# Macaron layer: FP4-grid gated FFN, selective-scan mixer, second gated FFN

A Trainium2 kernel in raw Bass, and a series of changes to it. Each change is traced through the code, then its result is given.

The kernel runs a gated feed-forward stage, a Mamba-style mixer and a second feed-forward stage, each written as one program per engine. The feed-forward programs step over pairs of 128-token tiles through `span`, which unrolls the first and last steps and puts the middle into a `Fori` loop whose body holds eight steps. The mixer runs 64 slots per batch, 16 for each of four channel chunks: the tensor engine replicates inputs into `ps_du`, the vector engine scans into the ring `w`, gpsimd multiplies the ring entries, and `sum_quad` sums four entries at a time into `ps_y`. The finished chunk of `ps_y` is gated into `u`, which the "O" jobs project to the output. Each engine works through its own queue, and counted semaphores such as `scan_done`, `hc_done`, `y_made` and `yg_done` order the engines against each other.

## The inputs

The reference program's inputs, by name, type and shape:

~~~text
L0_attn_hidden_states: float32 [8, 1024, 256]
L0_attn_norm_w: float32 [256]
L0_attn_norm_b: float32 [256]
L0_attn_in_proj_w: float32 [256, 1024]
L0_attn_conv_w: float32 [512, 4]
L0_attn_conv_b: float32 [512]
L0_attn_x_proj_w: float32 [512, 96]
L0_attn_dt_proj_w: float32 [64, 512]
L0_attn_dt_proj_b: float32 [512]
L0_attn_A_log: float32 [512, 16]
L0_attn_D_param: float32 [512]
L0_attn_out_proj_w: float32 [512, 256]
L0_ffn_w_gate: float32 [704, 256]
L0_ffn_w_up: float32 [704, 256]
L0_ffn_w_down: float32 [256, 704]
~~~

## The kernel

This version passes the check below. Parts that the changes do not touch are left out, as marked.

~~~python
from contextlib import ExitStack
import concourse.bass as bass
from concourse import mybir
ALU = mybir.AluOpType
ACT = mybir.ActivationFunctionType
AX_X = mybir.AxisListType.X
F32 = mybir.dt.float32
BF16 = mybir.dt.bfloat16
P = 128
EPS = 1e-5
QBLOCK = 16
BELOW_ONE = 1.0 - 2.0**-23
KNEE = 2.0**22 * 77.0 / 64.0
ROOT = (0.17 * 2.0**22) ** 0.5
def span(eng, step, first, last, body, base):
    lo = body
    rounds = (last - body - lo) // body
    for i in range(first, lo):
        step(i, base + i)
    with eng.Fori(0, rounds) as it:
        for j in range(body):
            step(lo + j, it * body + (base + lo + j))
    for i in range(lo + rounds * body, last):
        step(i, base + i)
def blocks(ap):
    return ap.rearrange("p (n b) -> p n b", b=QBLOCK)
def spread(ap):
    return ap.unsqueeze(2).to_broadcast([ap.shape[0], ap.shape[1], QBLOCK])
class Alloc:
    def __init__(self, nc, ctx, prefix, at=None):
        self.nc, self.ctx, self.prefix, self.at = nc, ctx, prefix, at
    def sb(self, name, shape, dt=F32):
        if self.at is not None:
            size = 2 if dt == BF16 else 4
            for n in shape[1:]:
                size *= n
            t = self.nc.alloc_sbuf_tensor_at(self.prefix + name, shape, dt, offset=self.at)
            self.at += -(-size // 32) * 32
            return t
        return self.ctx.enter_context(self.nc.sbuf_tensor(self.prefix + name, shape, dt))
    def ps(self, name, shape, dt=F32):
        return self.ctx.enter_context(self.nc.psum_tensor(self.prefix + "ps_" + name, shape, dt))
    def sem(self, name):
        return self.nc.alloc_semaphore(name=self.prefix + name)
CHUNKS = 4
SLOTS = 16
NCH = 8
NST = 16
TAPS = 4
RANK = 64
QT = 256
RING = 8
class MixerConstants:
    def __init__(self, a, D, DI, XP):
        KD = D // P
        self.w_in = a.sb("w_in", [P, KD, 2 * DI])
        self.w_x = a.sb("w_x", [P, CHUNKS, XP])
        self.w_dt = a.sb("w_dt", [RANK, DI])
        self.w_out = a.sb("w_out", [P, CHUNKS, D])
        self.cw = a.sb("conv_w", [P, CHUNKS, TAPS])
        self.cb = a.sb("conv_b", [P, CHUNKS])
        self.dtb = a.sb("dt_b", [P, CHUNKS])
        self.dpar = a.sb("d_param", [P, CHUNKS])
        self.nw = a.sb("norm_w", [P, KD])
        self.nb = a.sb("norm_b", [P, KD])
        self.aneg = a.sb("a_neg", [P, DI // NCH])
        self.conv_diag = a.sb("conv_diag", [P, CHUNKS, TAPS, P])
        self.d_diag = a.sb("d_diag", [P, CHUNKS, P])
        self.sel = a.sb("sel", [P, 4, P], BF16)
        self.sel_bc = a.sb("sel_bc", [P, 2, P])
        self.red = a.sb("red", [P, 4, 4, NCH])
        self.mhalf = a.sb("minus_half", [P, 2])
        self.one_eps = a.sb("one_and_eps", [P, 2])
        self.eps_sq = a.sb("eps_squared", [P, 2])
        self.minus = a.sb("minus_one", [P, 2])
        self.zeros = a.sb("zeros", [P, CHUNKS, TAPS - 1])
class Preparation:
    PARTS = ((0, 4), (4, 8), (8, 11))
    def __init__(self, nc, ctx, psum, ident, wgu, wd, wgu_out, wd_out, stored, const, weights, params, at):
# ... lines 80 to 83 left out
        F, D = self.w_gate.shape
# ... lines 85 to 119 left out
        self.mixer_loads = 16 * (6 + 3 * CHUNKS + 2 * (D // P))
    def rows(self, w, lo, hi):
        return w[lo:hi, :].rearrange("(s p) d -> p s d", p=min(P, hi - lo))
    def sync(self, sp, j):
        if j == -5:
            g = (self.F // P) * P
            half = self.F - g
            second = self.raw[1][:, :].rearrange("p (s d) -> p s d", d=self.D)
            sp.dma_start(second[:, 0:1, :], self.rows(self.w_gate, 512, g)).then_inc(self.loaded[1], 16)
            sp.dma_start(second[0:half, 1:2, :], self.rows(self.w_gate, g, self.F)).then_inc(self.loaded[1], 16)
            sp.dma_start(second[half:P, 1:2, :], self.rows(self.w_up, 0, P - half)).then_inc(self.loaded[1], 16)
            sp.dma_start(second[:, 2:4, :], self.rows(self.w_up, P - half, 3 * P - half)).then_inc(self.loaded[1], 16)
        if j == 0:
            const, p = self.const, self.params
            loads = [(const.w_in[:, :, :], p["in_proj_w"].rearrange("(k p) n -> p k n", p=P)),
                     (const.w_x[:, :, :], p["x_proj_w"].rearrange("(c p) n -> p c n", p=P)),
                     (const.w_dt[:, :], p["dt_proj_w"]),
                     (const.w_out[:, :, :], p["out_proj_w"].rearrange("(c p) n -> p c n", p=P)),
                     (const.cw[:, :, :], p["conv_w"].rearrange("(c p) j -> p c j", p=P)),
                     (self.alog[:, :], p["A_log"].rearrange("(g d) n -> g (d n)", d=NCH))]
            vectors = [(const.cb, p["conv_b"]), (const.dtb, p["dt_proj_b"]), (const.dpar, p["D_param"]),
                       (const.nw, p["norm_w"]), (const.nb, p["norm_b"])]
            for to, of in loads:
                sp.dma_start(to, of).then_inc(self.mixer_loaded, 16)
            for to, of in vectors:
                for k in range(to.shape[1]):
                    sp.dma_start(to[:, k:k + 1], of[k * P:(k + 1) * P].rearrange("(p a) -> p a", a=1))\
                      .then_inc(self.mixer_loaded, 16)
    def scalar_loads(self, act):
        half = P - (self.F - (self.F // P) * P)
# ... lines 150 to 159 left out
    def block_scales(self, dve, w):
        V = self.nc.vector
        m, s, r = self.amax[w], self.scale[w], self.recip[w]
        dve.wait_ge(self.loaded[w], 64 if w == 1 else 16)
        self.dve_then(dve, V.tensor_reduce(m[:, :], blocks(self.raw[w][:, :]), AX_X, ALU.max,
                                           apply_absolute_value=True))
        self.dve_then(dve, V.tensor_scalar(s[:, :], m[:, :], 1.0 / 6.0, 1e-12, ALU.mult, ALU.max))
        self.dve_then(dve, V.reciprocal(r[:, :], s[:, :]))
        V.tensor_scalar(r[:, :], r[:, :], BELOW_ONE, None, ALU.mult).then_inc(self.scales_done, 1)
    def to_grid(self, dve, w):
        V = self.nc.vector
# ... lines 171 to 176 left out
    def vector(self, dve, j, point):
        at = (j, point)
        if at == (-3, 0):
            self.block_scales(dve, 0)
        elif at == (-2, 0):
            self.block_scales(dve, 1)
            self.block_scales(dve, 2)
            self.to_grid(dve, 0)
        elif at == (-1, 0):
            self.to_grid(dve, 1)
        elif at == (-1, 1):
            self.to_grid(dve, 2)
            self.block_scales(dve, 3)
        elif at == (0, 1):
            self.to_grid(dve, 3)
        elif at == (2, 0):
            dve.wait_ge(self.ident_done, 1)
            self.nc.vector.tensor_reduce(self.red8[:, :], self.ident[:, :].rearrange("p (n d) -> p d n", d=NCH),
                                         AX_X, ALU.add).then_inc(self.red8_done, 1)
    def pool_then(self, pool, ins):
        self.const_steps += 1
        ins.then_inc(self.const_step, 1)
        pool.wait_ge(self.const_step, self.const_steps)
    def divide(self, pool, w):
        pool.wait_ge(self.scales_done, w + 1)
        self.nc.gpsimd.tensor_tensor(blocks(self.xn[w][:, :]), blocks(self.raw[w][:, :]), spread(self.recip[w][:, :]),
                                     ALU.mult).then_inc(self.divided, 1)
    def gpsimd(self, pool, j):
        G, const, ident = self.nc.gpsimd, self.const, self.ident
        if j == -4:
            G.memset(ident[:, :], 0.0).then_inc(self.ident_zero, 1)
            pool.wait_ge(self.ident_zero, 1)
            G.affine_select(out=ident[:, :], in_=ident[:, :], compare_op=ALU.not_equal, fill=1.0,
                            base=0, pattern=[[-1, P]], channel_multiplier=1).then_inc(self.ident_done, 1)
            G.memset(const.mhalf[:, :], -0.5)
            G.memset(const.one_eps[:, :], 1.0 + EPS)
            G.memset(const.eps_sq[:, :], EPS * EPS)
            G.memset(const.minus[:, :], -1.0)
            G.memset(const.zeros[:, :, :], 0.0)
            G.memset(const.sel_bc[:, :, :], 0.0)
            G.memset(const.red[:, :, :, :], 0.0)
            self.pool_then(pool, G.memset(const.sel[:, :, :], 0.0))
        elif j == -3:
            self.divide(pool, 0)
        elif j == -2:
            self.divide(pool, 1)
            self.divide(pool, 2)
        elif j == 0:
            self.divide(pool, 3)
        elif 1 <= j <= 4:
            v = const.sel[:, j - 1, :].rearrange("p (n d) -> p n d", d=NCH)
            for s in range(3):
                self.pool_then(pool, G.affine_select(out=v, in_=v, compare_op=ALU.not_equal, fill=1.0,
                                                     base=-(32 * s + 8 * (j - 1)), pattern=[[0, NST], [-1, NCH]],
                                                     channel_multiplier=1))
        elif 5 <= j <= 6:
            v = const.sel_bc[:, j - 5, :].rearrange("p (n d) -> p n d", d=NCH)
            self.pool_then(pool, G.affine_select(out=v, in_=v, compare_op=ALU.not_equal, fill=1.0,
                                                 base=-(RANK + NST * (j - 5)), pattern=[[-1, NST], [0, NCH]],
                                                 channel_multiplier=1))
        elif j == 7:
            pool.wait_ge(self.red8_done, 1)
            for i in range(4):
                G.tensor_copy(const.red[:, i, i, :], self.red8[:, :])
# ... lines 241 to 252 left out
    def tensor(self, pe, j, point):
        at = (j, point)
        if at == (-1, 0):
            pe.wait_ge(self.ident_done, 1)
            self.turn_part(pe, 0)
            self.turn_part(pe, 1)
        elif at == (0, 1):
            self.turn_part(pe, 2)
        elif at == (1, 0):
            pe.wait_ge(self.quantised, 4)
            pe.wait_ge(self.kept, 6)
            for n in range(3):
                to = self.psum[:, self.bank_of(6 + n), :]
                for i in range(2):
                    k = 2 * n + i
                    c = min(P, self.F - k * P)
                    for s in range(self.ND):
                        col = (i * self.ND + s) * P
                        ins = self.nc.tensor.transpose(to[0:c, col:col + P],
                                                       self.raw[3][:, s * self.F + k * P:s * self.F + k * P + c],
                                                       self.ident[:, :])
                ins.then_inc(self.turned, 1)
        elif at == (3, 0):
            pe.wait_ge(self.alog_sorted, 1)
            pe.wait_ge(self.kept, 9)
            n = self.DI // NCH
            self.nc.tensor.transpose(self.psum[:, 0, 0:n], self.alog_nd[:, :], self.ident[0:n, 0:n])\
                .then_inc(self.alog_turned, 1)
# ... lines 281 to 340 left out
class FfnSignals:
    def __init__(self, a):
# ... lines 343 to 373 left out
        self.hmagic_done = a.sem("hmagic_done")
        self.hround_done = a.sem("hround_done")
        self.hq_done = a.sem("hq_done")
        self.h_turned = a.sem("h_turned")
        self.hT_kept = a.sem("hT_kept")
        self.down_done = a.sem("down_done")
        self.y_done = a.sem("y_done")
        self.y_stored = [a.sem(f"y_stored{r}") for r in range(4)]
        self.y_stats_done = a.sem("y_stats_done")
        self.y_mv_done = a.sem("y_mv_done")
        self.y_var_scaled = a.sem("y_var_scaled")
        self.y_var_done = a.sem("y_var_done")
        self.y_rstd_done = a.sem("y_rstd_done")
# ... lines 387 to 390 left out
class Programs:
    def __init__(self, sync, vector, gpsimd, scalar, tensor):
        self.sync, self.vector, self.gpsimd, self.scalar, self.tensor = sync, vector, gpsimd, scalar, tensor
FIRST, REST = "first", "rest"
def bank(psum, first, count=1):
    return psum[:, first:first + count, :].rearrange("p a b -> p (a b)")
def ffn(nc, ctx, psum, call, sig, src, dst, ident, wgu, wd,
        at, late_at=None, prep=None, stored=None, wgu_in=None, wd_in=None, dst_normed=None, const=None, ahead=None):
    T, D = src.shape[0] // (2 * P), src.shape[1]
    F = wgu.shape[2] // 2
    NX, NH = D // QBLOCK, F // QBLOCK
    KX, KH = D // P, -(-F // P)
    LASTK = F - (KH - 1) * P
# ... lines 404 to 440 left out
    LATE = 0 if dst_normed is None else 2
# ... lines 442 to 445 left out
    LAST = (KH - 1) * P
    V = nc.vector
    def units(j, *points):
        return [ahead.units[j, p] for p in points if (j, p) in ahead.units] if ahead is not None else []
    def on(j, i, off):
        return j + off >= 0 and (not isinstance(i, int) or j + off < T)
# ... lines 452 to 455 left out
    def sync(sp, part):
        def pair(dram, t):
            return dram[bass.ds(t * (2 * P), 2 * P), :].rearrange("(t p) d -> p t d", p=P)
        def step(j, i):
            if prep is not None:
                prep.sync(sp, j)
            for k in units(j, 0, 1, 2, 3, 4):
                ahead.sync(sp, k, sig.yn_stored)
            if on(j, i, -2):
                sp.wait_ge(sig.y_done, i * 2 - 2)
            if on(j, i, 6):
                sp.dma_start(x[:, (j + 6) % 8, :, :], pair(src, i + (6 - base))).then_inc(sig.x_loaded[(j + 6) % 8], 16)
            if on(j, i, -2):
                sp.dma_start(pair(dst, i - (base + 2)), y[:, (j - 2) % 4, :, :]).then_inc(sig.y_stored[(j - 2) % 4], 16)
            if dst_normed is not None and on(j, i, -5):
                sp.wait_ge(sig.yn_done, i - 4)
                sp.dma_start(pair(dst_normed, i - (base + 5)), yn[:, (j - 5) % 2, :, :])                  .then_inc(sig.yn_stored[(j - 5) % 2], 16)
        if part == FIRST:
            step(-6, base - 6)
            step(-5, base - 5)
            if wgu_in is not None:
                sp.dma_start(wgu[:, :, :], wgu_in).then_inc(sig.w_loaded, 16)
                sp.dma_start(wd[:, :, :], wd_in).then_inc(sig.w_loaded, 16)
            for j in range(-4, 0):
                step(j, base + j)
            return
        span(sp, step, 0, T + 2 + LATE * 3 // 2, 8, base)
        for r in range(4):
            sp.wait_ge(sig.y_stored[r], 16 * (T // 4) * (call + 1))
        if ahead is not None:
            ahead.sync_end(sp)
        if dst_normed is not None:
            for r in range(2):
                sp.wait_ge(sig.yn_stored[r], 16 * (T // 2))
        if stored is not None:
            sp.wait_ge(stored, 32)
    def vector(dve, part):
        if part == FIRST:
# ... lines 494 to 496 left out
        def gated(t, j, i):
            dve.wait_ge(sig.silu_done, i * 2 + (t + 1))
            if t == 0 and on(j, i, -2):
                dve.wait_ge(sig.hn_done, i - 1)
            V.tensor_tensor(h[:, j % 2, t * F:(t + 1) * F], sg[:, t, :], psG[:, F:2 * F], ALU.mult)\
             .then_inc(sig.h_done, 1)
        def result(t, j, i):
            dve.wait_ge(sig.down_done, i * 2 + (t - 3))
            if t == 0 and on(j, i, -6):
                dve.wait_ge(sig.y_stored[(j - 2) % 4], store_count(i - 6, j - 6, 4))
                if dst_normed is not None:
                    dve.wait_ge(sig.yn_done, i - 5)
            V.scalar_tensor_tensor(y[:, (j - 2) % 4, t, :], psD[t], 0.5, x[:, (j - 2) % 8, t, :],
                                   ALU.mult, ALU.add).then_inc(sig.y_done, 1)
        def step(j, i):
            X1, X2, S, H, L, Y = (on(j, i, off) for off in (1, 2, 4, 0, -1, -2))
            s2, l2 = j % 2, (j - 1) % 2
            if prep is not None:
                prep.vector(dve, j, 0)
            if H:
                gated(0, j, i)
# ... lines 518 to 524 left out
            if X1:
                dve.wait_ge(sig.xk_done, i + 2)
                if S:
                    dve.wait_ge(sig.stats_done, i + 5)
                    if on(j, i, 2):
                        dve.wait_ge(sig.shift_done, i + 3)
                V.scalar_tensor_tensor(xt[:, :], xk[:, :], KNEE, xt[:, :], ALU.add, ALU.add).then_inc(sig.xmagic_done, 1)
            if S:
                if not X1:
# ... lines 534 to 583 left out
            A = dst_normed is not None and on(j, i, -3)
# ... lines 585 to 607 left out
    def gpsimd(pool, part):
        G = nc.gpsimd
        def step(j, i):
# ... lines 611 to 637 left out
            if on(j, i, 0):
# ... lines 639 to 641 left out
                G.tensor_tensor(blocks(hn[:, j % 2, :]), blocks(h[:, j % 2, :]), spread(hr[:, :]),
                                ALU.mult).then_inc(sig.hn_done, 1)
            if dst_normed is not None and on(j, i, -3):
                pool.wait_ge(sig.y_mv_done, i - 2)
                if on(j, i, -4):
                    pool.wait_ge(sig.yn_done, i - 3)
                G.tensor_tensor(yvar[:, :], ymv[:, :, 1], const.one_eps[:, :], ALU.mult).then_inc(sig.y_var_scaled, 1)
                pool.wait_ge(sig.y_var_scaled, i - 2)
                G.tensor_tensor(yvar[:, :], yvar[:, :], const.eps_sq[:, :], ALU.add).then_inc(sig.y_var_done, 1)
                pool.wait_ge(sig.y_var_done, i - 2)
                G.tensor_tensor(yrstd[:, :], yvar[:, :], const.mhalf[:, :], ALU.pow).then_inc(sig.y_rstd_done, 1)
                pool.wait_ge(sig.y_rstd_done, i - 2)
                G.tensor_tensor(yshift[:, :], ymv[:, :, 0], yrstd[:, :], ALU.mult).then_inc(sig.y_mean_scaled, 1)
                pool.wait_ge(sig.y_mean_scaled, i - 2)
                G.tensor_tensor(yshift[:, :], yshift[:, :], const.minus[:, :], ALU.mult).then_inc(sig.y_shift_done, 1)
            if ahead is not None:
                ahead.pool(pool, j)
        if part == FIRST:
            pool.wait_ge(sig.const_set, call + 1)
            for j in range(-4, 0):
                step(j, base + j)
            return
        span(pool, step, 0, T + 1 + LATE, 8, base)
    def scalar(act, part):
        A = nc.scalar
        def keep_h(t, j, i):
            act.wait_ge(sig.h_turned, i * 2 + (t - 3))
            if on(j, i, -3):
                act.wait_ge(sig.down_done, i * 2 + (t - 5))
            hi = LAST + t * P
            A.activation(hT[:, t, 0:hi], psH[:, 0:hi], ACT.Copy).then_inc(sig.hT_kept, 1)
        def keep_x(t, j, i):
            act.wait_ge(sig.x_turned, i * 2 + (t + 3))
            if t == 0 and on(j, i, -1):
                act.wait_ge(sig.gate_up_done, i * 2)
            A.activation(xT[:, (j + 1) % 2, t * D:(t + 1) * D], psX[t], ACT.Copy).then_inc(sig.xT_kept, 1)
        def silu(t, j, i):
            act.wait_ge(sig.gate_up_done, i * 2 + (t + 1))
            A.activation(sg[:, t, :], psG[:, 0:F], ACT.Silu).then_inc(sig.silu_done, 1)
        def step(j, i):
            if prep is not None:
                prep.scalar(act, j, 0)
            if on(j, i, 1):
                act.wait_ge(sig.xt_done, i + 2)
                if on(j, i, 0):
                    act.wait_ge(sig.xround_done, i + 1)
                A.activation(xk[:, :], xt[:, :], ACT.Square, scale=ROOT).then_inc(sig.xk_done, 1)
            for k in units(j, 0):
                ahead.act(act, k)
            if on(j, i, -2):
                keep_h(0, j, i)
            if on(j, i, 0):
                silu(0, j, i)
            if on(j, i, -1):
                act.wait_ge(sig.hn_done, i)
                if on(j, i, -2):
                    act.wait_ge(sig.hround_done, i - 1)
                A.activation(hk[:, :], hn[:, (j - 1) % 2, :], ACT.Square, scale=ROOT).then_inc(sig.hk_done, 1)
            for k in units(j, 1):
                ahead.act(act, k)
# ... lines 702 to 712 left out
            for k in units(j, 2):
                ahead.act(act, k)
            if on(j, i, 1):
                keep_x(0, j, i)
            if on(j, i, -2):
                keep_h(1, j, i)
            if on(j, i, 0):
                silu(1, j, i)
            for k in units(j, 3):
                ahead.act(act, k)
            if on(j, i, 1):
                keep_x(1, j, i)
            for k in units(j, 4):
                ahead.act(act, k)
            if on(j, i, 2):
                act.wait_ge(sig.xrc_done, i + 3)
                A.activation(xr[:, :], xr[:, :], ACT.Copy, scale=BELOW_ONE).then_inc(sig.xr_done, 1)
            if on(j, i, 0):
                act.wait_ge(sig.hrc_done, i + 1)
                A.activation(hr[:, :], hr[:, :], ACT.Copy, scale=BELOW_ONE).then_inc(sig.hr_done, 1)
            if dst_normed is not None and on(j, i, -4):
                act.wait_ge(sig.y_shift_done, i - 3)
# ... lines 735 to 745 left out
    def tensor(pe, part):
        M = nc.tensor.matmul
# ... lines 748 to 835 left out
AHEAD, PLACES = 24, 5
FIRST_JOBS = [("T", 0), ("P", 0), ("P", 1), ("T", 1), ("C", 0), ("C", 1), ("C", 2), ("C", 3), ("P", 2), ("P", 3),
# ... lines 838 to 840 left out
FIRST_LOADS = {0: (0, 1), 5: (2,), 10: (3,)}
FIRST_SILU = {9: 0, 17: 1, 24: 2, 31: 3}
JOBS = [(0, "D", 2), (0, "D", 3), (1, "Z", 0), (2, "Z", 1), (4, "T", 0), (5, "P", 0), (6, "P", 1), (8, "O",
# ... lines 844 to 850 left out
PER_BATCH = {"T": 4, "P": 8, "C": 16, "X": 4, "B": 4, "D": 8, "Z": 8, "O": 4}
SILU_SLOTS = {13: 0, 26: 1, 37: 2, 45: 3}
LOAD_SLOTS = {0: (0, 1), 6: (2,), 15: (3,)}
LOG, ADD, SCALE = 2, 3, 4
CAST1, REST1, CAST2, CAST3 = 6, 7, 8, 9
SPREAD = 6
RES_SLOT = 50
SPREADS = 8
LATER = (0, 0, 0, 1)
STORE_SLOTS = {slot + 1: k for slot, kind, k in JOBS if kind == "O"}
GATE = 4
LAST_LOAD_SLOT = 48
LEAD = 2
QUAD = 6
# ... lines 865 to 885 left out
def mixer(nc, outer, psum, at, src, src_normed, dst, ident, B, const):
    N, D = src.shape
    L = N // B
    DI = CHUNKS * P
    XP = const.w_x.shape[2]
    KD = D // P
    SEL = 3 * 32
# ... lines 893 to 914 left out
    delta_dram = nc.dram_tensor("delta_rows", [2, DI, L], F32, kind="Internal").ap()
    S = a.sem
# ... lines 917 to 925 left out
    cast1, rest1, cast2, cast3 = S("cast1_du"), S("rest1_du"), S("cast2_du"), S("cast3_du")
    stacked = [S(f"stacked_du{p}") for p in range(2)]
    delta_kept = S("delta_kept")
    spread_in = [S(f"delta_spread{k}") for k in range(SPREADS)]
    rep_du = S("rep_du")
    exp_done, dbu_done, scan_done, hc_done = S("exp_done"), S("dbu_done"), S("scan_done"), S("hc_done")
    y_made, yg_done = S("y_made"), S("gate_done")
    res_in, out_stored = [S(f"res_in{k}") for k in range(4)], [S(f"out_stored{k}") for k in range(4)]
    def rounds(eng, program):
        for r in range(-1, B):
            program(r, r, False)
    def slots(r):
        return range(58 if r == -1 else 0, 64)
    def job_list(r, full):
        before = []
        if r == -1:
# ... lines 942 to 950 left out
    def nth(kind, b, n):
        return b * PER_BATCH[kind] + (n + 1)
    def core(r, full):
        return full or 0 <= r < B
    def ahead(r, R, slot, by):
        return (r, R, slot + by) if slot + by < 64 else (r + 1, R + 1, slot + by - 64)
    def chunk_turn(b, cc):
        return b * 2 + (cc // 2 if cc % 2 == 0 else (cc + 1) // 2)
    def chunk(b, c):
        return b * CHUNKS + (c + 1)
    def load_tokens(sy, b, q, first):
# ... lines 962 to 966 left out
    def restack(sy, r, c, s):
        sy.wait_ge([cast1, cast2, cast3][s], chunk(r, c))
        for q in range(4):
            sy.dma_start(stack[32 * s:32 * s + 32, c % 2, q, :], parts[32 * q:32 * q + 32, s, :])\
              .then_inc(stacked[c % 2], 16)
    def keep_delta(sy, b, par, c):
        sy.wait_ge(delta_done, chunk(b, c))
        sy.dma_start(delta_dram[par, c * P:(c + 1) * P, :], delta[:, :]).then_inc(delta_kept, 16)
    def log_delta(act, n):
        act.wait_ge(taken["D"], n * 2)
        nc.scalar.activation(du[:, :], du[:, :], ACT.Exp, scale=-1.0).then_inc(exp_abs, 1)
        act.wait_ge(exp_abs, n)
        nc.scalar.activation(du[:, :], du[:, :], ACT.Ln, bias=1.0).then_inc(log_done, 1)
    def add_delta(pool, n):
        pool.wait_ge(log_done, n)
        nc.gpsimd.tensor_tensor(delta[:, :], delta[:, :], du[:, :], ALU.add).then_inc(delta_done, 1)
    def scale_u(pool, b, par, cc, n):
        pool.wait_ge(delta_done, n)
        pool.wait_ge(silu_u, b * 4 + 4)
        nc.gpsimd.tensor_tensor(du[:, :], delta[:, :], u[par][:, cc, :], ALU.mult).then_inc(du_done, 1)
    def part1(act, n, before):
        act.wait_ge(du_done, n)
        if before is not None:
            act.wait_ge(*before)
        nc.scalar.activation(parts[:, 0, :], du[:, :], ACT.Copy).then_inc(cast1, 1)
    def leave1(pool, n):
        pool.wait_ge(cast1, n)
        nc.gpsimd.tensor_tensor(du[:, :], du[:, :], parts[:, 0, :], ALU.subtract).then_inc(rest1, 1)
    def part2(act, n):
        act.wait_ge(rest1, n)
        nc.scalar.activation(parts[:, 1, :], du[:, :], ACT.Copy).then_inc(cast2, 1)
    def part3(pool, n):
        pool.wait_ge(cast2, n)
        nc.gpsimd.tensor_tensor(parts[:, 2, :], du[:, :], parts[:, 1, :], ALU.subtract).then_inc(cast3, 1)
    def silu_quarter(act, b, par, q):
        act.wait_ge(taken["C"], b * 16 + 4 * (q + 1))
        v = u[par][:, :, q * QT:(q + 1) * QT]
        nc.scalar.activation(v, v, ACT.Silu).then_inc(silu_u, 1)
    def make(pe, r, R, kind, rel, n, bank):
        b = R + rel
        par = (r + rel) % 2
# ... lines 1008 to 1014 left out
        elif kind == "P":
            q, h = divmod(n, 2)
            pe.wait_ge(taken["T"], b * 4 + (q + 1))
            for c in range(2):
                for k in range(KD):
# ... lines 1020 to 1022 left out
        elif kind == "C":
            q, c = divmod(n, 4)
            pe.wait_ge(taken["P"], b * 8 + (2 * q + 2))
            for t in range(TAPS):
                ins = nc.tensor.matmul(job[:, 0:QT], const.conv_diag[:, c, t, :], xin[:, c, t:t + QT],
# ... lines 1028 to 1033 left out
        elif kind == "B":
            which, h = divmod(n, 2)
            pe.wait_ge(taken["X"], b * 4 + 4)
            ins = nc.tensor.matmul(job, const.sel_bc[RANK:RANK + 2 * NST, which, :],
                    xp[par][RANK:RANK + 2 * NST, h * 512:(h + 1) * 512], start=True, stop=True)
# ... lines 1039 to 1166 left out
    def nothing(eng, step=None):
        pass
# ... lines 1169 to 1172 left out
    def store_output(act, R, k):
        act.wait_ge(taken["O"], nth("O", R - 1, k))
        act.dma_start(dst[bass.ds((R - 1) * L + k * QT, QT), :].rearrange("(t p) d -> p t d", p=P),
                      xres[:, k, :, :]).then_inc(out_stored[k], 16)
    def run(block, after):
        @block.sync
        def _(sy):
            def spread_delta(r, R, slot):
                c, s = divmod(slot, SLOTS)
                n = R * 64 + (slot + 1)
                if s == 0:
                    sy.wait_ge(delta_kept, 16 * chunk(R, c))
                elif slot >= SPREADS or r > 0:
                    sy.wait_ge(scan_done, n - SPREADS + (1 if s == SLOTS - 1 else 0))
                row = c * P + 32 * (s % 4) + 8 * (s // 4)
                sy.dma_start(da[:, slot % SPREADS, :],
                             delta_dram[r % 2, row:row + NCH, :].unsqueeze(0).to_broadcast([NST, NCH, L]))\
                  .then_inc(spread_in[slot % SPREADS], 16)
            def program(r, R, full):
                for slot in slots(r):
                    if -1 < r < B - 1:
                        for q in LOAD_SLOTS.get(slot, ()):
                            load_tokens(sy, R + 1, q, False)
                    if r == B - 1 and slot == LAST_LOAD_SLOT:
                        sy.wait_ge(made["O"], nth("O", B - 2, 3))
                        for k in range(4):
                            sy.wait_ge(out_stored[k], 16 * 2)
                        after.sync(sy, FIRST)
                    c, s = divmod(slot, SLOTS)
                    if (c < 3 and core(r, full)) or (c == 3 and -1 < r < B - 1):
                        b, rb, cc = (R, r, c + 1) if c < 3 else (R + 1, r + 1, 0)
                        if s - LATER[c] == SCALE:
                            keep_delta(sy, b, rb % 2, cc)
                        for part, when in enumerate((CAST1, CAST2, CAST3)):
                            if s - LATER[c] == when:
                                restack(sy, b, cc, part)
                    rr, R2, at = ahead(r, R, slot, SPREAD)
                    if core(rr, full):
                        spread_delta(rr, R2, at)
            rounds(sy, program)
            for k in range(4):
                sy.wait_ge(out_stored[k], 16 * (B - 1))
            after.sync(sy, REST)
        @block.gpsimd
        def _(pool):
            G = nc.gpsimd
            def program(r, R, full):
                for slot in slots(r):
                    c, s = divmod(slot, SLOTS)
                    if core(r, full):
                        pool.wait_ge(scan_done, R * 64 + (slot + 1))
                        wt = w[:, slot % RING, :]
                        G.tensor_tensor(wt, wt, bc[r % 2][:, 1, :], ALU.mult).then_inc(hc_done, 1)
                    b, cc = (R, c + 1) if c < 3 else (R + 1, 0)
                    par = (r if c < 3 else r + 1) % 2
                    if (c < 3 and core(r, full)) or (c == 3 and -1 < r < B - 1):
                        n = chunk(b, cc)
                        if s - LATER[c] == ADD:
                            add_delta(pool, n)
                        if s - LATER[c] == SCALE:
                            scale_u(pool, b, par, cc, n)
                        if s - LATER[c] == REST1:
                            leave1(pool, n)
                        if s - LATER[c] == CAST3:
                            part3(pool, n)
            rounds(pool, program)
            after.gpsimd(pool, FIRST)
            after.gpsimd(pool, REST)
        @block.scalar
        def _(act):
            A = nc.scalar
            def load_residual(r, R, k):
                if r > 0:
                    act.wait_ge(out_stored[k], 16 * R)
                act.dma_start(xres[:, k, :, :],
                             src[bass.ds(R * L + k * QT, QT), :].rearrange("(t p) d -> p t d", p=P))\
                  .then_inc(res_in[k], 16)
            def program(r, R, full):
                jobs = job_list(r, full)
                for slot in slots(r):
                    c, s = divmod(slot, SLOTS)
                    for sl, kind, rel, n, bank, _ in jobs:
                        if sl == slot and kind not in "OZ":
                            take(act, r, full, R, kind, rel, n, bank)
                    rr, R2, at = ahead(r, R, slot, LEAD)
                    if core(rr, full):
                        act.wait_ge(spread_in[at % SPREADS], 16 * (R2 * (64 // SPREADS) + (at // SPREADS + 1)))
                        c2, s2 = divmod(at, SLOTS)
                        qi = 16 * c2 + 4 * (s2 % 4) + s2 // 4
                        A.activation(da[:, at % SPREADS, :], da[:, at % SPREADS, :], ACT.Exp,
                                     scale=const.aneg[:, qi:qi + 1]).then_inc(exp_done, 1)
                    if r >= 1 and slot in STORE_SLOTS:
                        store_output(act, R, STORE_SLOTS[slot])
                    if core(r, full) and RES_SLOT <= slot < RES_SLOT + 4:
                        load_residual(r, R, slot - RES_SLOT)
                    b, cc = (R, c + 1) if c < 3 else (R + 1, 0)
                    if (c < 3 and core(r, full)) or (c == 3 and -1 < r < B - 1):
                        n = chunk(b, cc)
                        if s - LATER[c] == LOG:
                            log_delta(act, n)
                        if s - LATER[c] == CAST1:
                            part1(act, n, (stacked[(cc + 1) % 2], 16 * 12 * chunk_turn(b, cc)))
                        if s - LATER[c] == CAST2:
                            part2(act, n)
                    if any(k == "Z" and sl == slot and n % 2 for sl, k, _, n, _, _ in jobs):
                        for sl, kind, rel, n, bank, _ in jobs:
                            if kind == "Z" and sl in (slot, slot - 1):
                                take(act, r, full, R, kind, rel, n, bank)
                    for sl, kind, rel, n, bank, _ in jobs:
                        if kind == "O" and sl == slot:
                            take_output(act, R, n, bank)
                    if -1 < r < B - 1 and slot in SILU_SLOTS:
                        silu_quarter(act, R + 1, (r + 1) % 2, SILU_SLOTS[slot])
            rounds(act, program)
            after.scalar(act, FIRST)
            after.scalar(act, REST)
        @block.vector
        def _(dve):
            V = nc.vector
            def gate(b, c):
                dve.wait_ge(y_made, chunk(b, c) * 4)
                dve.wait_ge(taken["Z"], chunk(b, c) * 2)
                V.tensor_tensor(u[b % 2][:, c, :], ps_y[:, :], zs[:, c % 2, :], ALU.mult).then_inc(yg_done, 1)
            def scan(r, R, slot):
                n = R * 64 + (slot + 1)
                dve.wait_ge(exp_done, n)
                dve.wait_ge(dbu_done, n)
                if slot >= 8 or r > 0:
                    dve.wait_ge(y_made, R * 16 + (slot - 8) // 4 + 1)
                V.tensor_tensor_scan(w[:, slot % RING, :], da[:, slot % SPREADS, :], ps_du[:, slot % 2, :], 0.0,
                                     ALU.mult, ALU.add).then_inc(scan_done, 1)
            def program(r, R, full):
                for slot in slots(r):
                    c, s = divmod(slot, SLOTS)
                    if core(r, full):
                        n = R * 64 + (slot + 1)
                        dve.wait_ge(rep_du, n)
                        if slot == 0:
                            dve.wait_ge(taken["B"], (R + 1) * 4)
                        V.tensor_tensor(ps_du[:, slot % 2, :], ps_du[:, slot % 2, :], bc[r % 2][:, 0, :], ALU.mult)\
                         .then_inc(dbu_done, 1)
                    if s == GATE and (c > 0 or r >= 1) and core(r, full):
                        gate(*((R, c - 1) if c > 0 else (R - 1, 3)))
                    if core(r, full):
                        scan(r, R, slot)
            rounds(dve, program)
            after.vector(dve, FIRST)
            gate(B - 1, CHUNKS - 1)
            after.vector(dve, REST)
        @block.tensor
        def _(pe):
            M = nc.tensor.matmul
            def sum_quad(r, R, m, h):
                c, i = divmod(m, 4)
                y = ps_y[:, h * 512:(h + 1) * 512]
                if i == 0 and h == 0 and (m > 0 or r > 0):
                    pe.wait_ge(yg_done, R * 4 + c)
                if h == 0:
                    pe.wait_ge(hc_done, R * 64 + 4 * (m + 1))
                for q in range(4):
                    ins = M(y[32 * q:32 * q + 32, :], const.red[:, i, :, :].rearrange("p a b -> p (a b)"),
                            w[:, (4 * m + q) % RING, h * 512:(h + 1) * 512],
                            start=(i == 0), stop=False, skip_group_check=True)
                if i == 3:
                    ins = M(y, const.d_diag[:, c, :], u[r % 2][:, c, h * 512:(h + 1) * 512],
                            start=False, stop=True, skip_group_check=True)
                if h == 1:
                    ins.then_inc(y_made, 1)
            def replicate(r, R, slot):
                c, s = divmod(slot, SLOTS)
                i, q = divmod(s, 4)
                if s == 0:
                    pe.wait_ge(stacked[c % 2], 16 * 12 * (R * 2 + (c // 2 + 1)))
                if slot > 1 or r > 0:
                    pe.wait_ge(scan_done, R * 64 + (slot - 1))
                for h in range(2):
                    ins = M(ps_du[:, slot % 2, h * 512:(h + 1) * 512], const.sel[0:SEL, i, :],
                            stack[:, c % 2, q, h * 512:(h + 1) * 512], start=True, stop=True)
                ins.then_inc(rep_du, 1)
            def program(r, R, full):
                jobs = job_list(r, full)
                for slot in slots(r):
                    c, s = divmod(slot, SLOTS)
                    if slot == 0 and core(r, full):
                        replicate(r, R, 0)
                    if slot < 63 and core(r, full):
                        replicate(r, R, slot + 1)
                    for h in range(2):
                        m, late = divmod(slot - QUAD - h, 4)
                        if late == 0 and m >= 0 and core(r, full):
                            sum_quad(r, R, m, h)
                        if slot == QUAD + h - 4 and (full or r >= 1):
                            sum_quad(r - 1, R - 1, 15, h)
                    for sl, kind, rel, n, bank, prev in jobs:
                        if sl == slot:
                            if prev is not None:
                                pk, prel, pn = prev
                                pe.wait_ge(taken[pk], nth(pk, R + prel, pn))
                            make(pe, r, R, kind, rel, n, bank)
            rounds(pe, program)
            for h in range(2):
                sum_quad(B - 1, B - 1, 15, h)
            pe.wait_ge(yg_done, B * CHUNKS)
            after.tensor(pe, FIRST)
            after.tensor(pe, REST)
    units = {(AHEAD + k // PLACES, k % PLACES): k for k in range(len(FIRST_JOBS))}
    units.update({(32, 4): 40, (33, 1): 41, (33, 0): 42, (34, 0): 43, (35, 0): 44})
    first = Carried(units, first_sync, first_sync_end, first_act, first_pool, first_pe)
    last = Carried({(-1, 0): 0, (0, 1): 1, (0, 4): 2, (1, 1): 3, (2, 0): 4, (7, 0): 5},
                   last_sync, nothing, last_act, nothing, last_pe)
    return Mixer(first, last, run, first_end, early_end, late_at, late_end)
def macaron_kernel(nc, hidden, norm_w, norm_b, in_proj_w, conv_w, conv_b, x_proj_w, dt_proj_w, dt_proj_b,
                   A_log, D_param, out_proj_w, w_gate, w_up, w_down, out):
    B, L, D = hidden.shape
    F = w_gate.shape[0]
    tokens = hidden.rearrange("b l d -> (b l) d")
    result = out.rearrange("b l d -> (b l) d")
    after_ffn1 = nc.dram_tensor("after_ffn1", [B * L, D], F32, kind="Internal").ap()
    normed = nc.dram_tensor("normed_ffn1", [B * L, D], F32, kind="Internal").ap()
    after_mixer = nc.dram_tensor("after_mixer", [B * L, D], F32, kind="Internal").ap()
    with ExitStack() as ctx:
# ... lines 1394 to 1398 left out
        wgu_fp4 = nc.dram_tensor("w_gate_up_fp4", shapes[0], F32, kind="Internal").ap()
        wd_fp4 = nc.dram_tensor("w_down_fp4", shapes[1], F32, kind="Internal").ap()
# ... lines 1401 to 1417 left out
            def _(sp):
                one.sync(sp, FIRST)
                one.sync(sp, REST)
            @block.vector
            def _(dve):
                one.vector(dve, FIRST)
                one.vector(dve, REST)
            @block.gpsimd
            def _(pool):
                one.gpsimd(pool, FIRST)
                one.gpsimd(pool, REST)
            @block.scalar
            def _(act):
                one.scalar(act, FIRST)
                one.scalar(act, REST)
            @block.tensor
            def _(pe):
                one.tensor(pe, FIRST)
                one.tensor(pe, REST)
# ... lines 1437 to 1443 left out
_INS = ["L0_attn_hidden_states", "L0_attn_norm_w", "L0_attn_norm_b", "L0_attn_in_proj_w", "L0_attn_conv_w",
        "L0_attn_conv_b", "L0_attn_x_proj_w", "L0_attn_dt_proj_w", "L0_attn_dt_proj_b", "L0_attn_A_log",
        "L0_attn_D_param", "L0_attn_out_proj_w", "L0_ffn_w_gate", "L0_ffn_w_up", "L0_ffn_w_down"]
def kernel(**inputs):
# ... lines 1448 to 1454 left out
    for name in _INS:
        a = _np.ascontiguousarray(inputs[name])
        arrays[f"in_{name}_dram"] = a
        args.append(nc.dram_tensor(f"in_{name}_dram", a.shape, _mybir.dt.from_np(a.dtype), kind="ExternalInput").ap())
    shape = inputs["L0_attn_hidden_states"].shape
    args.append(nc.dram_tensor("out_0_dram", shape, _mybir.dt.float32, kind="ExternalOutput").ap())
# ... lines 1461 to 1464 left out
~~~

## The check

Each version is built for the chip and then run in the instruction-level simulator with its race detector on. The run must end, and the outputs must be finite and agree with the reference within bounds. A version can fail by a data race (a PSUM bank conflict among them), a semaphore race, a deadlock, NaN or inf, wrong values, a read of memory that it has not written, or a refusal by the build. The simulator fills memory that was never written with NaN and refuses most reads of bytes that still belong to an earlier tile.

## Change 1, to the kernel above

~~~diff
--- before.py
+++ after.py
@@ -929,7 +929,7 @@
     spread_in = [S(f"delta_spread{k}") for k in range(SPREADS)]
     rep_du = S("rep_du")
     exp_done, dbu_done, scan_done, hc_done = S("exp_done"), S("dbu_done"), S("scan_done"), S("hc_done")
-    y_made, yg_done = S("y_made"), S("gate_done")
+    y_made, y_taken, yg_done = S("y_made"), S("y_taken"), S("gate_done")
     res_in, out_stored = [S(f"res_in{k}") for k in range(4)], [S(f"out_stored{k}") for k in range(4)]
     def rounds(eng, program):
         for r in range(-1, B):
@@ -998,6 +998,13 @@
     def part3(pool, n):
         pool.wait_ge(cast2, n)
         nc.gpsimd.tensor_tensor(parts[:, 2, :], du[:, :], parts[:, 1, :], ALU.subtract).then_inc(cast3, 1)
+    def take_y(act, b, c):
+        act.wait_ge(y_made, chunk(b, c) * 4)
+        nc.scalar.activation(u[b % 2][:, c, :], ps_y[:, :], ACT.Copy).then_inc(y_taken, 1)
+    def gate(pool, b, c):
+        pool.wait_ge(y_taken, chunk(b, c))
+        pool.wait_ge(taken["Z"], chunk(b, c) * 2)
+        nc.gpsimd.tensor_tensor(u[b % 2][:, c, :], u[b % 2][:, c, :], zs[:, c % 2, :], ALU.mult).then_inc(yg_done, 1)
     def silu_quarter(act, b, par, q):
         act.wait_ge(taken["C"], b * 16 + 4 * (q + 1))
         v = u[par][:, :, q * QT:(q + 1) * QT]
@@ -1223,6 +1230,8 @@
                         pool.wait_ge(scan_done, R * 64 + (slot + 1))
                         wt = w[:, slot % RING, :]
                         G.tensor_tensor(wt, wt, bc[r % 2][:, 1, :], ALU.mult).then_inc(hc_done, 1)
+                    if s == GATE and (c > 0 or r >= 1) and core(r, full):
+                        gate(pool, *((R, c - 1) if c > 0 else (R - 1, 3)))
                     b, cc = (R, c + 1) if c < 3 else (R + 1, 0)
                     par = (r if c < 3 else r + 1) % 2
                     if (c < 3 and core(r, full)) or (c == 3 and -1 < r < B - 1):
@@ -1236,6 +1245,7 @@
                         if s - LATER[c] == CAST3:
                             part3(pool, n)
             rounds(pool, program)
+            gate(pool, B - 1, CHUNKS - 1)
             after.gpsimd(pool, FIRST)
             after.gpsimd(pool, REST)
         @block.scalar
@@ -1261,6 +1271,8 @@
                         qi = 16 * c2 + 4 * (s2 % 4) + s2 // 4
                         A.activation(da[:, at % SPREADS, :], da[:, at % SPREADS, :], ACT.Exp,
                                      scale=const.aneg[:, qi:qi + 1]).then_inc(exp_done, 1)
+                    if s == GATE and (c > 0 or r >= 1) and core(r, full):
+                        take_y(act, *((R, c - 1) if c > 0 else (R - 1, 3)))
                     if r >= 1 and slot in STORE_SLOTS:
                         store_output(act, R, STORE_SLOTS[slot])
                     if core(r, full) and RES_SLOT <= slot < RES_SLOT + 4:
@@ -1284,15 +1296,12 @@
                     if -1 < r < B - 1 and slot in SILU_SLOTS:
                         silu_quarter(act, R + 1, (r + 1) % 2, SILU_SLOTS[slot])
             rounds(act, program)
+            take_y(act, B - 1, CHUNKS - 1)
             after.scalar(act, FIRST)
             after.scalar(act, REST)
         @block.vector
         def _(dve):
             V = nc.vector
-            def gate(b, c):
-                dve.wait_ge(y_made, chunk(b, c) * 4)
-                dve.wait_ge(taken["Z"], chunk(b, c) * 2)
-                V.tensor_tensor(u[b % 2][:, c, :], ps_y[:, :], zs[:, c % 2, :], ALU.mult).then_inc(yg_done, 1)
             def scan(r, R, slot):
                 n = R * 64 + (slot + 1)
                 dve.wait_ge(exp_done, n)
@@ -1311,13 +1320,10 @@
                             dve.wait_ge(taken["B"], (R + 1) * 4)
                         V.tensor_tensor(ps_du[:, slot % 2, :], ps_du[:, slot % 2, :], bc[r % 2][:, 0, :], ALU.mult)\
                          .then_inc(dbu_done, 1)
-                    if s == GATE and (c > 0 or r >= 1) and core(r, full):
-                        gate(*((R, c - 1) if c > 0 else (R - 1, 3)))
                     if core(r, full):
                         scan(r, R, slot)
             rounds(dve, program)
             after.vector(dve, FIRST)
-            gate(B - 1, CHUNKS - 1)
             after.vector(dve, REST)
         @block.tensor
         def _(pe):
~~~

The change replaces the vector engine's gating multiply with a scalar copy of ps_y into u, signalled by y_taken, and a gpsimd multiply by zs. Two things are to be checked: whether every read of a chunk of u falls on the right side of the writes by take_y and gate, and whether the new waits on y_made, y_taken and taken["Z"] can always be met in their in-order queues.

`sum_quad` raises `y_made` on the last matmul of each quad, which for `i == 3` is the one reading u against `const.d_diag`. Matmuls complete in program order (the Trainium skill, "TensorE: Matmul & The Clock Gate"), so `y_made` at `chunk(b, c) * 4` ends those reads. `scale_u` read u earlier still, because the chunk's scans and `hc_done` are built on its `du`. `gate` waits for `y_taken`, then raises `yg_done`. In round R the "O" jobs, from slot 8, follow slot 6's `pe.wait_ge(yg_done, R * 4 + c)`; the last batch's follow `pe.wait_ge(yg_done, B * CHUNKS)`. Both semaphores collect 4B - 1 increments in the rounds and one after.

The closing quad of chunk c - 1 is issued at tensor slots 16c + 2 and 16c + 3. The replicate before it needs scans through slot 16c + 2, whose exp left the scalar queue at slot 16c; `take_y` waits at 16c + 4. There gpsimd already waits for the scan of 16c + 4, which previously sat behind the vector gate's same `taken["Z"]` count. After the rounds, the last closing quad waits for `hc_done`, which gpsimd raises inside its rounds, before the final `gate`. No circle is added.

Verdict: it passes the check.

Result: the version passed the check.

## Change 2, to the kernel above

~~~diff
--- before.py
+++ after.py
@@ -55,7 +55,9 @@
         KD = D // P
         self.w_in = a.sb("w_in", [P, KD, 2 * DI])
         self.w_x = a.sb("w_x", [P, CHUNKS, XP])
-        self.w_dt = a.sb("w_dt", [RANK, DI])
+        dt_sel = a.sb("w_dt_and_sel_bc", [P, DI])
+        self.w_dt = dt_sel[0:RANK, :]
+        self.sel_bc = dt_sel[:, 0:2 * P].rearrange("p (w n) -> p w n", w=2)
         self.w_out = a.sb("w_out", [P, CHUNKS, D])
         self.cw = a.sb("conv_w", [P, CHUNKS, TAPS])
         self.cb = a.sb("conv_b", [P, CHUNKS])
@@ -67,7 +69,6 @@
         self.conv_diag = a.sb("conv_diag", [P, CHUNKS, TAPS, P])
         self.d_diag = a.sb("d_diag", [P, CHUNKS, P])
         self.sel = a.sb("sel", [P, 4, P], BF16)
-        self.sel_bc = a.sb("sel_bc", [P, 2, P])
         self.red = a.sb("red", [P, 4, 4, NCH])
         self.mhalf = a.sb("minus_half", [P, 2])
         self.one_eps = a.sb("one_and_eps", [P, 2])
~~~

The change places w_dt and sel_bc in one SBUF tensor, with w_dt on its first RANK rows and sel_bc on the first 2 * P columns of all rows. Two things are to be checked: whether the load of w_dt is ordered after the memset of sel_bc, and whether the affine_select passes over sel_bc are ordered against that load and preserve the w_dt rows.

The shared tensor has DI = 4 * 128 = 512 columns. w_dt takes rows 0 to 63 of all of them, and sel_bc takes columns 0 to 255 of all 128 rows, so rows 0 to 63 of columns 0 to 255 belong to both. At `j == -4` gpsimd runs `G.memset(const.sel_bc[:, :, :], 0.0)`, which carries no increment; the next signal is `const_step`, on the memset of `const.sel`. On the sync queue `prep.sync(sp, j)` opens each step, and at `j == 0` it goes straight to `sp.dma_start(to, of)`. The waits printed inside that step stand under `on(j, i, -2)` and `on(j, i, -5)`, false until j = 2. Nothing places the load after the memset. A memset landing second zeroes half of w_dt, so this is a data race with real harm.

The affine_select passes, at j = 5 and 6, fill rows 64 to 95 and keep the values of rows 0 to 63. They still rewrite those rows. They come later than the memset in gpsimd's own queue, behind its wait on `const_step`; the step numbers alone do not place them behind the load on the sync queue.

Verdict: it fails with a data race.

Result: the version failed with a data race.

~~~text
RaceCondition: Single-core race (core 0)
WRITE(mix_w_dt_and_sel_bc) without proper synchronization with prior op WRITE(mix_w_dt_and_sel_bc) which is Pool instruction #13, but this WRITE is only synchronized with Pool instructions through #4. The current op is SDMA packets on HWDGE queue of SP (qSPDynamicHW) engines 0,1,2,3,4,5,6,7,8,9,10,11,12,13,14,15 (#12 on engine 0).
Prior Instruction I-1975 :  PL Memset out=[dt.float32@mix_w_dt_and_sel_bc_set:[[512, 128], [1, 256]]] mode=Const constant=0 
Current Instruction I-143 :  SP DMACopy out=[dt.float32@mix_w_dt_and_sel_bc_set:[[512, 64], [1, 512]]] in=[dt.float32@in_L0_attn_dt_proj_w_dram_set:[[512, 64], [1, 512]]] queue=qSPDynamicHW mode=Copy oob_is_err=True cce_op=AluOpType.bypass single_packet=False ant_dge_precooked=False  update:S[prep_mixer_loaded]+=16
~~~

## Change 3, to the kernel above

~~~diff
--- before.py
+++ after.py
@@ -139,6 +139,7 @@
                      (self.alog[:, :], p["A_log"].rearrange("(g d) n -> g (d n)", d=NCH))]
             vectors = [(const.cb, p["conv_b"]), (const.dtb, p["dt_proj_b"]), (const.dpar, p["D_param"]),
                        (const.nw, p["norm_w"]), (const.nb, p["norm_b"])]
+            sp.wait_ge(self.const_step, 1)
             for to, of in loads:
                 sp.dma_start(to, of).then_inc(self.mixer_loaded, 16)
             for to, of in vectors:
@@ -230,6 +231,8 @@
                                                      base=-(32 * s + 8 * (j - 1)), pattern=[[0, NST], [-1, NCH]],
                                                      channel_multiplier=1))
         elif 5 <= j <= 6:
+            if j == 5:
+                pool.wait_ge(self.mixer_loaded, self.mixer_loads)
             v = const.sel_bc[:, j - 5, :].rearrange("p (n d) -> p n d", d=NCH)
             self.pool_then(pool, G.affine_select(out=v, in_=v, compare_op=ALU.not_equal, fill=1.0,
                                                  base=-(RANK + NST * (j - 5)), pattern=[[-1, NST], [0, NCH]],
~~~

The change makes the sync engine wait on const_step before the mixer parameter loads, and makes gpsimd wait for mixer_loaded to reach mixer_loads before the first affine_select on sel_bc. Two things are to be checked: whether the increments of mixer_loaded add up to mixer_loads, and whether the two new waits leave no cycle between the sync and gpsimd queues.

`loads` has six entries. `vectors` has three tensors of CHUNKS = 4 columns and two of D // P columns, and the inner loop issues one transfer per column. At 16 each this is 16 * (6 + 12 + 2 * (D // P)), equal to `16 * (6 + 3 * CHUNKS + 2 * (D // P))`. The gpsimd wait is therefore met once every one of these transfers has delivered its full increment.

The first increment of `const_step` sits on the memset of `const.sel` at `j == -4`. That branch waits only for gpsimd's own `ident_zero` and `const_step`; ahead of it stands `pool.wait_ge(sig.const_set, call + 1)`, which the kernel above already has and whose increment is among the lines left out. The sync queue reaches its new wait at `j == 0`, having passed steps -6 to -1, where `on(j, i, -2)` and `on(j, i, -5)` are false and pairs 0 to 5 of `src` are issued. After the wait, all mixer loads follow one another with no further wait between them. The gpsimd wait stands at `j == 5`, in the eight steps that `span` unrolls first. The edges run from gpsimd step -4 to sync step 0 to gpsimd step 5, and none returns. `w_dt` and `sel_bc` are separate tensors here, so the waits only delay work.

Verdict: it passes the check.

Result: the version passed the check.
